# A change to a kernel

A Trainium2 kernel in raw Bass. Each change is traced through the code before it is run; then its result is given, and at the end why.

## The inputs

From the reference program:

~~~python
kernel_name = 'mk_seq_postln_d1_jaxref_r4_3487b8'
~~~

The reference program's inputs, by name, type and shape:

~~~text
L0_attn_x: float32 [8, 512, 256]
L0_attn_c_attn_w: float32 [768, 256]
L0_attn_c_attn_b: float32 [768]
L0_attn_q2l_w: float32 [32, 16]
L0_attn_q2l_b: float32 [32]
L0_attn_kv2l_w: float32 [32, 16]
L0_attn_kv2l_b: float32 [32]
L0_attn_l2o_w: float32 [16, 32]
L0_attn_l2o_b: float32 [16]
L0_attn_wqk_w: float32 [32, 32]
L0_attn_wqk_b: float32 [32]
L0_attn_cproj_w: float32 [256, 256]
L0_attn_cproj_b: float32 [256]
L0_ffn_norm_g: float32 [256]
L0_ffn_norm_b: float32 [256]
L0_ffn_slot_g: float32 [256]
L0_ffn_slot_b: float32 [256]
L0_ffn_scale: float32 [1]
L0_ffn_slot_embeds: float32 [16, 64, 256]
L0_ffn_Wg: float32 [16, 256, 512]
L0_ffn_bg: float32 [16, 512]
L0_ffn_Wu: float32 [16, 256, 512]
L0_ffn_bu: float32 [16, 512]
L0_ffn_Wd: float32 [16, 512, 256]
L0_ffn_bd: float32 [16, 256]
~~~

## The kernel

This version passes the check below. Parts that the changes do not touch are left out, as marked.

~~~python
import concourse.bass as bass
from concourse import mybir
B, T, C = 8, 512, 256
H, HD, L = 16, 16, 32
E, S, F, DO = 16, 64, 512, 256
P = 128
GH = P // L
G = H // GH
NT = T // P
NC = C // P
NS = E * S // P
NF = F // P
# ... lines 13 to 21 left out
QUAD = 4
GROUP_SLOTS = 8
SPAN = G * GROUP_SLOTS
MAX_UNITS = ((0, 0, 4), (1, 0, 4), (2, 0, 2), (2, 2, 2), (3, 0, 2), (3, 2, 2))
EXP_UNITS = ((0, 0, 2), (0, 2, 2), (1, 0, 2), (1, 2, 2), (2, 0, 4), (3, 0, 4))
# ... lines 27 to 31 left out
POOL_AT = {"sin": -27.31, "add": -23.69, "klo": -21.17, "mask": 1.94, "bias": 41.5}
SP_AT = {"xt": -66.0, "x": 31.25, "stack": -19.9, "store": 89.0}
def order(at, front=(), last=(), join=()):
    todo = []
    def add(slot, step):
        todo.append((slot + at[step[0]], len(todo), step))
    for b in range(B):
        for name in at:
            if name in ("lat", "wqk", "neg", "yT", "khi", "qhi", "y", "shuffle", "cos", "qlo", "negmax", "sin", "add", "klo", "stack", "place"):
                for g in range(G):
                    add(SPAN * b + GROUP_SLOTS * g, (name, b, g))
            elif name in ("max", "exp"):
                for g in range(G):
                    for u in range(len(MAX_UNITS)):
                        add(SPAN * b + GROUP_SLOTS * g + UNIT_SLOTS * u, (name, b, g, u))
            elif name in ("pv", "mask"):
                for g in range(G):
                    for j in range(NT):
                        add(SPAN * b + GROUP_SLOTS * g + UNIT_SLOTS * EXP_LAST[j], (name, b, g, j))
            elif name in ("seT", "seh", "sel"):
                for c in range(NC if b == 0 else 0):
                    add(0, (name, b, c))
            elif name not in ("wv", "wlat", "blat", "kvrows", "slotg", "senorm", "sestat", "sescale") or b == 0:
                add(SPAN * b, (name, b))
    attention = [step for _, _, step in sorted(todo)]
    steps, n = [], 0
    for w in range(-2, B):
        for name, ahead, *more in (last if w == B - 1 else front):
            b = ahead if name == "weight" else w + ahead
            if 0 <= b < B:
                left = join[n] if n < len(join) else 0
                while len(attention) > left:
                    steps.append(attention.pop(0))
                steps.append((name, b, *more))
                n += 1
    return steps + attention
def fills(steps):
    free, left = list(range(RING)), [0] * QUAD
    slot_of, turn_of = {}, {}
    last = max(n for n, s in enumerate(steps) if s[0] in MISC_STEPS + ("pv",))
    for n, s in enumerate(steps):
        if n == last:
            free.insert(0, RING)
        if s[0] in PAIR_STEPS:
            r = free.pop(0)
            free.append(r)
# ... lines 78 to 105 stand in the diff
    ALU, ACT, AX = mybir.AluOpType, mybir.ActivationFunctionType, mybir.AxisListType
    pe_steps = order(PE_AT, PE_FRONT, PE_LAST, PE_JOIN)
    slot_of, turn_of, FILLS = fills(pe_steps)
# ... lines 109 to 111 left out
    c2_dram = nc.dram_tensor("c2_dram", (B, P, NS * T), f32).ap()
    sl_dram = nc.dram_tensor("sl_dram", (E, P, NC, B, S), f32).ap()
    KB = 1024
    at = [(nc.sbuf_base + 63) // 64 * 64]
    def place(name, shape, dt, offset=None):
        size = 2 if dt == bf16 else 4
        for n in shape[1:]:
            size *= n
        size = (size + 31) // 32 * 32
        base = at[0] if offset is None else offset
        if offset is None:
            at[0] += size
        assert base + size <= nc.sbuf_usable_end, (name, base + size)
        return nc.alloc_sbuf_tensor_at(name, shape, dt, offset=base)
    ident = place("ident", [P, P], f32)
    rowsum_r = place("rowsum_r", [P, B, NT], f32)
    const_end = at[0]
    ng = place("ng", [P, NC], f32)
    nb_ = place("nb_", [P, NC], f32)
# ... lines 131 to 141 left out
    lat = place("lat", [P, 2, T], f32)
# ... lines 143 to 166 left out
    blat = place("blat", [P, 2, G], f32)
    cpb = place("cpb", [P, C], f32)
    negmax_at = at[0]
    negmax = place("negmax", [P, G, 2, GH, NT], f32)
    zeros = place("zeros", [P, GH, NT], f32)
    mx = place("mx", [P, G, GH, NT], f32)
# ... lines 173 to 177 left out
    sg = place("sg", [P, NC], f32)
    sb_ = place("sb_", [P, NC], f32)
    ss = place("ss", [P, 1], f32)
# ... lines 181 to 189 stand in the diff
    kvr = place("kvr", [L, P], f32)
    l2r = place("l2r", [L, P], f32)
    l2b = place("l2b", [1, P], f32)
# ... lines 193 to 201 left out
    se = place("se", [P, NS, C], f32, temp_at + 18 * KB)
    seT = place("seT", [P, NC, E * S], f32, temp_at + 26 * KB)
    at[0] = attn_at
    z = [place(f"z{i + 1}", [P, NT, C], f32) for i in range(2)]
    zh = [place(f"zh{i}", [P, NT, C], f32r) for i in range(2)]
    zl = [place(f"zl{i}", [P, NT, C], f32r) for i in range(2)]
    xn = place("xn", [P, NC, T], f32)
    xnh = place("xnh", [P, NC, T], f32r)
    xnl = place("xnl", [P, NC, T], f32r)
    s1s, c1, dh, dl = [], [], [], []
# ... lines 212 to 220 left out
    e2 = [place(f"e2{i}", [P, 2, T], f32) for i in range(4)]
# ... lines 222 to 225 left out
    sls = [place(f"sls{i}", [P, NC, 512], f32) for i in range(2)]
# ... lines 227 to 262 left out
    c2 = [place(f"c2{i}", [P, NS, T], f32, raw_at[i]) for i in range(2)]
# ... lines 264 to 270 left out
    ring = [nc.alloc_psum_tensor(f"ring{r}", [P, 2, 512], f32) for r in range(RING)]
    tail = nc.alloc_psum_tensor("tail", [P, 2, 512], f32)
    misc, ybank = tail[:, 0, :], tail[:, 1, :]
    pairs = ring + [tail]
    sem = nc.alloc_semaphore
# ... lines 276 to 280 left out
    pair_filled = [sem(f"pair_filled{r}") for r in range(QUAD)]
    pair_drained = [sem(f"pair_drained{r}") for r in range(QUAD)]
    misc_filled, misc_drained = sem("misc_filled"), sem("misc_drained")
    y_filled, y_drained = sem("y_filled"), sem("y_drained")
# ... lines 285 to 288 left out
    stacked = [sem(f"stacked{g}") for g in range(G)]
    max_placed = [sem(f"max_placed{g}") for g in range(G)]
    neg_ready = sem("neg_ready")
    masked = sem("masked")
    ln_ready, applied = sem("ln_ready"), sem("applied")
    x1_stored, z_stored = sem("x1_stored"), sem("z_stored")
# ... lines 295 to 302 stand in the diff
    bias_loaded = [sem(f"bias_loaded{i}") for i in range(2)]
    w_high, w_low, w_low_pool = sem("w_high"), sem("w_low"), sem("w_low_pool")
    gated, hid_high, hid_low = sem("gated"), sem("hid_high"), sem("hid_low")
    down_filled, down_drained = sem("down_filled"), sem("down_drained")
    eo_placed = [sem(f"eo_placed{i}") for i in range(2)]
    c2_loaded = [[sem(f"c2_loaded{i}_{k}") for k in range(NS // 2)] for i in range(2)]
# ... lines 309 to 313 left out
    def slot(step):
        return slot_of[step]
    def fill_count(step, done=1):
        return turn_of[step] + done
    def misc_count(step, done=1):
        return misc_no[step] + done
    def last_read(engine, g):
        read = ("exp", B - 1, g, len(EXP_UNITS) - 1)
        engine.wait_ge(pair_filled[slot(read)], fill_count(read))
    def group(b, g, done=1):
        return b * G + g + done
    def bcast(ap, shape):
        return ap.to_broadcast(shape)
# ... lines 327 to 344 left out
    def gu_count(p, i, f, done=1):
# ... lines 346 to 352 left out
        nc.tensor.matmul(dst, lh, rh, start=first, stop=False)
        nc.tensor.matmul(dst, ll, rh, start=False, stop=False)
        return nc.tensor.matmul(dst, lh, rl, start=False, stop=last)
    def fp(ap):
        return ap.bitcast(f32)
# ... lines 358 to 365 left out
    with nc.Block() as block:
        @block.sync
        def _(sp):
# ... lines 369 to 389 left out
            def load_weight(p, i, k):
                e = 2 * p + i
                dst, src = (
# ... lines 393 to 402 left out
            for st in order(SP_AT, SP_FRONT, SP_LAST, SP_JOIN):
# ... lines 404 to 413 left out
                elif name == "stack":
                    g, src = st[2], stg[st[2] % 2]
                    sp.wait_ge(misc_drained, misc_count(("wqk", b, g)))
                    sp.wait_ge(k_low, group(b, g))
                    if b:
                        done = ("exp", b - 1, g, len(EXP_UNITS) - 1)
# ... lines 420 to 424 left out
                    )):
                        for h in range(GH):
                            rows = slice(h * L, (h + 1) * L)
# ... lines 428 to 432 left out
                elif name == "z":
                    if b < 2:
                        for read in (("lat", B - 1, G - 1), ("v", B - 1)):
                            sp.wait_ge(pair_filled[slot(read)], fill_count(read))
                        load_z(b)
                    else:
                        sp.wait_ge(pair_filled[slot(("zT", b - 2))], fill_count(("zT", b - 2)))
                        sp.wait_ge(z_low, b - 1)
# ... lines 441 to 447 left out
                elif name == "c2":
                    n = st[2]
                    sp.wait_ge(pair_drained[slot(st)], fill_count(st))
                    sp.dma_start(c2_dram[b, :, 2 * n * T:2 * (n + 1) * T], c2s[n][:, :, :]).then_inc(c2_stored[n], 16)
                elif name == "weight":
                    if st == ("weight", 0, 1):
                        read = ("s1", B - 1, NT - 1)
# ... lines 455 to 462 stand in the diff
                    sp.wait_ge(pair_drained[slot(st)], fill_count(st))
                    for d in range(NC):
                        dst = sl_dram[h * (E // 2):(h + 1) * (E // 2), :, d, b, :].rearrange("e p s -> p e s")
                        sp.dma_start(dst, sls[h][:, d, :].rearrange("p (e s) -> p e s", s=S)).then_inc(sl_stored[h], 16)
# ... lines 467 to 483 left out
            sp.wait_ge(sl_stored[1], B * NC * 16)
# ... lines 485 to 539 left out
        def _(pool):
            nc.gpsimd.memset(ident[:, :], 0.0).then_inc(pool_ready, 1)
# ... lines 542 to 546 left out
            for m in (ident, identb):
# ... lines 548 to 554 left out
            nc.gpsimd.memset(fp(qks[KS_ROWS:KS_ROWS + 2, :, 1, :, :]), 1.0).then_inc(pool_ready, 1)
            pool.wait_ge(pool_ready, POOL_SETUP)
            pool.wait_ge(setup_dve, GBD_DVE)
            g3 = gbd[:, :].rearrange("p (h o) -> p h o", o=HD)
            nc.gpsimd.affine_select(out=g3, in_=g3, compare_op=ALU.is_ge, fill=0.0, base=0,
                                    pattern=[[-HD, P // HD], [0, HD]], channel_multiplier=1).then_inc(gbd_masked, 1)
            pool.wait_ge(gbd_masked, 1)
# ... lines 562 to 568 stand in the diff
                    pool.wait_ge(shuffled, group(b, g))
                    nc.gpsimd.tensor_tensor(out=rot[:, :, :], in0=rot[:, :, :], in1=sin2, op=ALU.mult).then_inc(sined, 1)
                elif name == "add":
                    g = st[2]
                    pool.wait_ge(sined, group(b, g))
                    pool.wait_ge(cosed, group(b, g))
                    nc.gpsimd.tensor_tensor(out=rope[:, :, :], in0=rope[:, :, :], in1=rot[:, :, :], op=ALU.add).then_inc(roped, 1)
                elif name == "klo":
                    g = st[2]
                    pool.wait_ge(k_high, group(b, g))
                    nc.gpsimd.tensor_tensor(out=stg[g % 2][:, 3, :], in0=rope[:, 1, :], in1=fp(stg[g % 2][:, 2, :]),
                                            op=ALU.subtract).then_inc(k_low, 1)
                elif name == "mask":
                    g, j = st[2:]
                    for u, unit in enumerate(EXP_UNITS):
                        if unit[0] == j:
                            done = ("exp", b, g, u)
                            pool.wait_ge(pair_drained[slot(done)], fill_count(done))
                    m = pt[j % 2][:, :, 0:P]
                    nc.gpsimd.affine_select(out=m, in_=m, compare_op=ALU.is_ge, fill=0.0, base=0,
                                            pattern=[[0, GH], [1, P]], channel_multiplier=-1).then_inc(masked, 1)
                elif name == "bias":
                    if b == 0:
                        pool.wait_ge(in_tail, IN_TAIL * 16)
# ... lines 593 to 602 stand in the diff
                nc.gpsimd.tensor_tensor(out=wul[i][:, :, :], in0=wu[i][:, :, :], in1=fp(wuh[i][:, :, :]), op=ALU.subtract).then_inc(w_low_pool, 1)
            def expert(p, i, more):
                if more:
                    split_low(p + i, 1 - i)
                for f in range(NF):
                    n = (2 * p + i) * NF + f
                    pool.wait_ge(hid_high, n + 1)
                    nc.gpsimd.tensor_tensor(out=hl[:, f, :], in0=hid[f % 2][:, :], in1=fp(hh[:, f, :]), op=ALU.subtract).then_inc(hid_low, 1)
# ... lines 611 to 618 left out
        def _(act):
# ... lines 620 to 624 left out
            ):
                act.dma_start(dst, src).then_inc(landed, 16)
# ... lines 627 to 631 left out
            for st in order(ACT_AT, ACT_FRONT, ACT_LAST, ACT_JOIN):
                name, b = st[:2]
                if st in slot_of:
                    tile = pairs[slot(st)]
                    full, empty = pair_filled[slot(st)], pair_drained[slot(st)]
# ... lines 637 to 649 left out
                elif name == "wlat":
                    for w in range(2):
                        act.wait_ge(lat_made, w + 1)
                        for odd in range(2):
                            src = ring[1 + w][:, odd, :].rearrange("p (c m l) -> p c m l", c=NC, m=NC)
# ... lines 655 to 661 left out
                elif name == "seT":
                    c = st[2]
                    act.wait_ge(full, fill_count(st))
                    nc.scalar.activation(seT[:, c, :].rearrange("p (k s) -> p k s", k=2), tile[:, :, :], ACT.Identity,
                                         bias=sb_[:, c:c + 1], scale=sg[:, c:c + 1]).then_inc(empty, 1)
                elif name == "seh":
                    c = st[2]
                    done = ("seT", b, c)
# ... lines 670 to 682 left out
                elif name == "neg":
# ... lines 684 to 687 left out
                    if b:
                        done = ("exp", b - 1, g, len(EXP_UNITS) - 1)
# ... lines 690 to 697 left out
                elif name == "y":
                    g = st[2]
                    act.wait_ge(y_filled, group(b, g))
                    if group(b, g, 0):
                        read = ("yT", b, g - 1) if g else ("yT", b - 1, G - 1)
                        act.wait_ge(misc_filled, misc_count(read))
                    nc.scalar.activation(ys[:, :], ybank[:, :], ACT.Copy).then_inc(y_drained, 1)
                elif name == "yTT":
                    act.wait_ge(full, fill_count(st))
                    if b:
                        read = ("cproj", b - 1)
                        act.wait_ge(pair_filled[slot(read)], fill_count(read))
                    nc.scalar.activation(yT_[:, :, :], tile[:, :, :], ACT.Copy).then_inc(empty, 1)
                elif name == "apply":
                    act.wait_ge(ln_ready, b + 1)
                    act.wait_ge(x1_stored, b * 16)
                    for w, dst in enumerate((x1, x[b % 2])):
                        for t in range(NT):
                            last = nc.scalar.activation(dst[:, t, :], x[b % 2][:, t, :], ACT.Identity, bias=nmean[:, w, t:t + 1], scale=ny[:, w, t:t + 1])
                    last.then_inc(applied, 1)
                elif name == "xn":
                    act.wait_ge(pair_drained[slot(("zT", b))], fill_count(("zT", b)))
                    if b:
                        for t in range(NT):
                            read = ("s1", b - 1, t)
                            act.wait_ge(pair_filled[slot(read)], fill_count(read))
                    nc.scalar.activation(xnh[:, :, :], xn[:, :, :], ACT.Copy).then_inc(xn_high, 1)
                elif name == "zh":
                    act.wait_ge(z_loaded[b % 2], (b // 2 + 1) * 16)
                    if b >= 2:
                        read = ("slots", b - 2, 1)
                        act.wait_ge(pair_filled[slot(read)], fill_count(read))
                    nc.scalar.activation(zh[b % 2][:, :, :], z[b % 2][:, :, :], ACT.Copy).then_inc(z_high, 1)
                elif name == "s1":
                    n = st[2]
                    act.wait_ge(s1_max, b * NT + n + 1)
                    if (b, n) == (0, 0):
                        act.wait_ge(cosed, B * G)
                        act.wait_ge(roped, B * G)
                        act.wait_ge(k_low, B * G)
                        act.wait_ge(misc_filled, misc_count(("wqk", B - 1, G - 1)))
                        for g in range(G):
                            act.wait_ge(stacked[g], B * 3 * GH * 16)
# ... lines 741 to 771 stand in the diff
                    act.wait_ge(c2_stored[n], b * 16)
                    if b == 0 and n < 2:
                        last_read(act, 0)
                    elif b == 0:
                        act.wait_ge(y_filled, B * G)
# ... lines 777 to 782 stand in the diff
                if f == 0:
                    act.wait_ge(bias_loaded[i], (p + 1) * 32)
                nc.scalar.activation(gate[f % 2][:, :], ring[gu_slot(i, f)][:, 0, :], ACT.Gelu, bias=bias_e[i][:, f:f + 1]).then_inc(gated, 1)
            def hid_split(p, i, f):
# ... lines 787 to 789 left out
                nc.scalar.activation(hh[:, f, :], hid[f % 2][:, :], ACT.Copy).then_inc(hid_high, 1)
# ... lines 791 to 829 left out
        def _(dve):
# ... lines 831 to 848 left out
            def blink(ins):
                chain[0] += 1
                ins.then_inc(dve_chain, 1)
                dve.wait_ge(dve_chain, chain[0])
# ... lines 853 to 859 left out
            for st in order(DVE_AT, DVE_FRONT, DVE_LAST, DVE_JOIN):
# ... lines 861 to 924 left out
                elif name == "shuffle":
                    g = st[2]
                    src = ("lat", b, g)
# ... lines 928 to 930 left out
                elif name == "cos":
                    g, src = st[2], ("lat", b, st[2])
                    dve.wait_ge(pair_drained[slot(src)], fill_count(src))
                    dve.wait_ge(k_low, group(b, g, 0))
                    if group(b, g, 0):
                        read = ("wqk", b, g - 1) if g else ("wqk", b - 1, G - 1)
# ... lines 937 to 949 left out
                elif name == "negmax":
                    g = st[2]
                    for r in range(QUAD):
                        done = [fill_count(s) for s in (("max", b, g, u) for u in range(len(MAX_UNITS))) if slot(s) == r]
# ... lines 954 to 959 left out
                elif name == "yT":
                    g = st[2]
                    dve.wait_ge(misc_filled, misc_count(st))
                    if b and g == 0:
                        read = ("yTT", b - 1)
# ... lines 965 to 974 left out
                elif name == "ln":
                    src = ("cproj", b)
                    dve.wait_ge(pair_drained[slot(src)], fill_count(src))
# ... lines 978 to 985 left out
                    blink(nc.vector.tensor_scalar(out=nv[:, 1, :], in0=meanvar[:, 0:NT, 1], scalar1=1.0 + EPS, scalar2=EPS * EPS,
                                                  op0=ALU.mult, op1=ALU.add))
                    rsqrt_of(blink, nv[:, :, :], ny[:, :, :], nt_[:, :, :])
                    nc.vector.scalar_tensor_tensor(out=nmean[:, :, :], in0=bcast(meanvar[:, 0:NT, 0].unsqueeze(1), [P, 2, NT]), scalar=-1.0,
                                                   in1=ny[:, :, :], op0=ALU.mult, op1=ALU.mult).then_inc(ln_ready, 1)
                elif name == "zT":
                    dve.wait_ge(full, fill_count(st))
# ... lines 993 to 995 left out
                    for c in range(NC):
                        last = nc.vector.tensor_scalar(out=xn[:, c, :], in0=tile[:, c, :], scalar1=ng[:, c:c + 1], scalar2=nb_[:, c:c + 1],
                                                       op0=ALU.mult, op1=ALU.add)
                    last.then_inc(empty, 1)
                elif name == "xn":
                    dve.wait_ge(xn_high, b + 1)
                    nc.vector.tensor_tensor(out=xnl[:, :, :], in0=xn[:, :, :], in1=fp(xnh[:, :, :]), op=ALU.subtract).then_inc(xn_low, 1)
                elif name == "s1":
# ... lines 1004 to 1040 stand in the diff
                    dve.wait_ge(sl_stored[h], b * NC * 16)
# ... lines 1042 to 1050 stand in the diff
            assert chain[0] == CHAIN, chain[0]
            def hidden(p, i, f):
                n = (2 * p + i) * NF
                dve.wait_ge(gated, n + f + 1)
                dve.wait_ge(hid_low, n + max(f - 1, 0))
                nc.vector.scalar_tensor_tensor(out=hid[f % 2][:, :], in0=ring[gu_slot(i, f)][:, 1, :], scalar=bias_e[i][:, NF + f:NF + f + 1],
                                               in1=gate[f % 2][:, :], op0=ALU.add, op1=ALU.mult).then_inc(gu_drained[gu_slot(i, f)], 1)
            def drain_down(p, i, tile=tail):
                dve.wait_ge(down_filled, 2 * p + i + 1)
                dve.wait_ge(eo_placed[i], p * 32)
                for m in range(2):
                    last = nc.vector.tensor_tensor(out=est[i][:, 2 * m:2 * m + 2, :], in0=tile[:, m, :].rearrange("p (q o) -> p q o", q=2),
                                                   in1=bcast(bdb[i][:, :].unsqueeze(1), [P, 2, DO]), op=ALU.add)
# ... lines 1064 to 1123 left out
        def _(pe):
            pe.wait_ge(in_lat, IN_LAT * 16)
            nc.tensor.matmul(ring[0][:, 0, 0:P], kvr[:, :], l2r[:, :], start=True, stop=True).then_inc(gbd_made, 1)
            for w in range(2):
                for g in range(G):
                    rows, m = slice(g % 2 * 64, g % 2 * 64 + 64), 2 * w + g // 2
                    for c in range(NC):
                        dst = ring[1 + w][:, g % 2, (c * NC + g // 2) * P:(c * NC + g // 2 + 1) * P]
# ... lines 1132 to 1139 left out
            for st in pe_steps:
# ... lines 1141 to 1245 left out
                elif name == "cproj":
                    src = ("yTT", b)
                    pe.wait_ge(pair_drained[slot(src)], fill_count(src))
# ... lines 1249 to 1254 left out
                    last.then_inc(full, 1)
                elif name == "zT":
                    pe.wait_ge(z_loaded[b % 2], (b // 2 + 1) * 16)
                    for c in range(NC):
                        for t in range(NT):
                            last = nc.tensor.transpose(tile[:, c, t * P:(t + 1) * P], z[b % 2][:, t, c * P:(c + 1) * P], ident[:, :])
                    last.then_inc(full, 1)
                elif name == "s1":
# ... lines 1263 to 1267 left out
                    rows = slice(t * P, (t + 1) * P)
                    for k in range(2):
                        cols = slice(k * 512, (k + 1) * 512)
# ... lines 1271 to 1292 stand in the diff
                    if n == 0:
                        for t in range(NT):
                            src = ("s1", b, t)
                            pe.wait_ge(pair_drained[slot(src)], fill_count(src))
                    for k in range(2):
                        for t in range(NT):
                            last = nc.tensor.transpose(tile[:, k, t * P:(t + 1) * P], c1[b % 2][:, t, (2 * n + k) * P:(2 * n + k + 1) * P], ident[:, :])
# ... lines 1300 to 1308 stand in the diff
                        for t in range(NT):
                            last = mm3(tile[:, d, :], zh[b % 2][:, t, d * P:(d + 1) * P], zl[b % 2][:, t, d * P:(d + 1) * P], dh[h][:, t, :], dl[h][:, t, :],
                                       t == 0, t == NT - 1)
                    last.then_inc(full, 1)
            def gate_up(p, i, f):
                r = gu_slot(i, f)
                pe.wait_ge(gu_drained[r], gu_count(p, i, f, 0))
                if first(p) and i * NF + f < RING:
                    pe.wait_ge(pair_drained[r], FILLS[r])
# ... lines 1318 to 1320 left out
                cols = slice(f * P, (f + 1) * P)
                for k, (wh, wlo) in enumerate(((wgh[i], wgl[i]), (wuh[i], wul[i]))):
                    for c in range(NC):
                        last = mm3(ring[r][:, k, :], wh[:, c, cols], wlo[:, c, cols], slh[i][:, c, :], sll[i][:, c, :], c == 0, c == NC - 1)
                last.then_inc(gu_filled[r], 1)
            def down_step(p, i, tile=tail):
# ... lines 1327 to 1330 left out
                if first(p) and i == 0:
                    pe.wait_ge(pair_drained[RING], FILLS[RING])
                for m in range(B // 2):
                    rows = slice(m * P, (m + 1) * P)
# ... lines 1335 to 1423 left out
~~~

## The check

Each version is built for the chip and then run in the instruction-level simulator with its race detector on. The run must end, and the outputs must be finite and agree with the reference within bounds. A version can fail by a data race, a semaphore race, a deadlock, NaN or inf, wrong values, a read of memory that it has not written, or a refusal by the build. The simulator fills memory that was never written with NaN and refuses most reads of bytes that still belong to an earlier tile. The race detector takes semaphore waits and drains, with what follows from them, as order. Queue order serves between TensorE's matmuls and transposes, except in the row-tile case below; on another engine it does not order a compute instruction's write after an earlier compute instruction's read, whatever the distance. It also counts as data races, when nothing orders them, two engines on one PSUM bank and 32-partition quadrant, reads included; two matmuls from different row tiles of one tiling mode into one bank and quadrant; and two Pool instructions in which different Q7 cores both read or both write the same 16 partitions, the cores being counted from each operand's start partition. A wait on an engine's compute instruction covers its earlier compute instructions. Most reads of SBUF or PSUM bytes last written under another tensor's name are refused, padding included.

## Change 1, to the kernel above

~~~diff
--- before.py
+++ after.py
@@ -78,28 +78,29 @@
             slot_of[s], turn_of[s] = r, left[r]
             left[r] += 1
     return slot_of, turn_of, left
-PE_FRONT = (("zT", 1), ("c2", 0, 0), ("c2", 0, 1), ("s2", 0, 0), ("s2", 0, 1), ("s2", 0, 2), ("slots", -1, 1), ("d", 0, 0),
-            ("s2", 0, 3), ("d", 0, 1), ("s1", 1, 0), ("d", 0, 2), ("s1", 1, 1), ("s1", 1, 2), ("d", 0, 3), ("s1", 1, 3),
-            ("slots", 0, 0), ("c2", 0, 2), ("c2", 0, 3))
-ACT_FRONT = (("c2", 0, 0), ("c2", 0, 1), ("xn", 1), ("s2", 0, 0), ("s2", 0, 1), ("s2", 0, 2), ("zh", 1), ("d", 0, 0), ("d", 0, 1),
-             ("s2", 0, 3), ("d", 0, 2), ("s1", 1, 0), ("s1", 1, 1), ("d", 0, 3), ("s1", 1, 2), ("s1", 1, 3), ("c2", 0, 2), ("c2", 0, 3))
-DVE_FRONT = (("zT", 1), ("s2", 0, 0), ("s2", 0, 1), ("s2", 0, 2), ("e2", 0, 0), ("xn", 1), ("e2", 0, 1), ("e2", 0, 2), ("slots", -1, 1),
-             ("s2", 0, 3), ("d", 0, 0), ("d", 0, 1), ("e2", 0, 3), ("s1", 1, 0), ("d", 0, 2), ("s1", 1, 1), ("s1", 1, 2), ("d", 0, 3),
-             ("s1", 1, 3), ("slots", 0, 0), ("rows", 1))
+PE_FRONT = (("topT", 0), ("zT", 1), ("c2", 0, 0), ("c2", 0, 1), ("topB", 0), ("sumT", -1, 1), ("slots", -1, 1), ("sumB", -1, 1),
+            ("c2", 0, 2), ("c2", 0, 3), ("s1", 1, 0), ("s1", 1, 1), ("s1", 1, 2), ("s1", 1, 3), ("sumT", 0, 0), ("slots", 0, 0), ("sumB", 0, 0))
+ACT_FRONT = (("c2", 0, 0), ("c2", 0, 1), ("xn", 1), ("e", 0, 0), ("e", 0, 1), ("sumB", -1, 1), ("c2", 0, 2), ("c2", 0, 3), ("e", 0, 2),
+             ("s1", 1, 0), ("e", 0, 3), ("s1", 1, 1), ("zh", 1), ("s1", 1, 2), ("s1", 1, 3), ("sumB", 0, 0))
+DVE_FRONT = (("topT", 0), ("zT", 1), ("sub", 0, 0), ("sub", 0, 1), ("xn", 1), ("sub", 0, 2), ("sub", 0, 3), ("sumT", -1, 1),
+             ("slots", -1, 1), ("s1", 1, 0), ("s1", 1, 1), ("s1", 1, 2), ("sumT", 0, 0), ("s1", 1, 3), ("slots", 0, 0), ("rows", 1))
+POOL_FRONT = (("lo", 0, 0), ("lo", 0, 1), ("sum", 0, 0), ("lo", 0, 2), ("lo", 0, 3), ("sum", 0, 1), ("zl", 1))
 SP_FRONT = (("c2", 0, 0), ("c2", 0, 1), ("slots", -1, 1), ("z", 2), ("slots", 0, 0), ("c2", 0, 2), ("c2", 0, 3))
-PE_LAST = (("s2", 0, 0), ("s2", 0, 1), ("s2", 0, 2), ("slots", -1, 1), ("d", 0, 0), ("s2", 0, 3), ("d", 0, 1), ("d", 0, 2), ("slots", 0, 0),
-           ("d", 0, 3), ("c2", 0, 0), ("c2", 0, 1), ("c2", 0, 2), ("c2", 0, 3), ("slots", 0, 1))
-ACT_LAST = (("s2", 0, 0), ("s2", 0, 1), ("s2", 0, 2), ("d", 0, 0), ("s2", 0, 3), ("d", 0, 1), ("d", 0, 2), ("weight", 0, 1), ("d", 0, 3),
-            ("weight", 0, 2), ("weight", 0, 3), ("c2", 0, 0), ("c2", 0, 1), ("c2", 0, 2), ("c2", 0, 3), ("weight", 0, 0))
-DVE_LAST = (("s2", 0, 0), ("s2", 0, 1), ("s2", 0, 2), ("e2", 0, 0), ("e2", 0, 1), ("slots", -1, 1), ("s2", 0, 3), ("d", 0, 0), ("e2", 0, 2),
-            ("d", 0, 1), ("e2", 0, 3), ("d", 0, 2), ("slots", 0, 0), ("d", 0, 3), ("weight", 0, 1), ("weight", 0, 3), ("weight", 0, 0), ("slots", 0, 1))
+PE_LAST = (("topT", 0), ("c2", 0, 0), ("c2", 0, 1), ("topB", 0), ("sumT", -1, 1), ("slots", -1, 1), ("sumB", -1, 1), ("c2", 0, 2), ("c2", 0, 3),
+           ("sumT", 0, 0), ("slots", 0, 0), ("sumB", 0, 0), ("sumT", 0, 1), ("slots", 0, 1), ("sumB", 0, 1))
+ACT_LAST = (("c2", 0, 0), ("c2", 0, 1), ("e", 0, 0), ("e", 0, 1), ("sumB", -1, 1), ("e", 0, 2), ("c2", 0, 2), ("c2", 0, 3), ("e", 0, 3),
+            ("weight", 0, 1), ("sumB", 0, 0), ("weight", 0, 2), ("weight", 0, 3), ("sumB", 0, 1), ("weight", 0, 0))
+DVE_LAST = (("topT", 0), ("sub", 0, 0), ("sub", 0, 1), ("sub", 0, 2), ("sub", 0, 3), ("sumT", -1, 1), ("slots", -1, 1),
+            ("sumT", 0, 0), ("weight", 0, 1), ("slots", 0, 0), ("sumT", 0, 1), ("weight", 0, 3), ("weight", 0, 0), ("slots", 0, 1))
+POOL_LAST = (("lo", 0, 0), ("lo", 0, 1), ("sum", 0, 0), ("lo", 0, 2), ("lo", 0, 3), ("sum", 0, 1))
 SP_LAST = (("weight", 0, 1), ("weight", 0, 2), ("weight", 0, 3), ("slots", -1, 1), ("slots", 0, 0), ("weight", 0, 0), ("weight", 1, 0),
            ("c2", 0, 0), ("c2", 0, 1), ("c2", 0, 2), ("c2", 0, 3), ("slots", 0, 1))
-PE_JOIN = (55, 28, 28, 23, 23, 18, 18, 18, 17, 17, 14, 12, 12, 12, 5, 3, 3, 1, 1)
-ACT_JOIN = (29, 23, 18, 18, 15, 14, 12, 12, 12, 11, 10, 10, 9, 9, 8, 8, 3, 2, 1, 1, 1, 1, 1, 1, 1, 1, 1, 1, 1, 1, 1, 1, 1, 1)
-DVE_JOIN = (21, 16, 9, 8, 6, 6, 5, 5, 5, 5, 5, 5, 5, 5, 5, 5, 5, 4, 4, 3, 3, 2, 2, 2, 1)
-SP_JOIN = (6, 5, 2, 2, 1, 1, 1, 1, 1, 1)
-PAIR_STEPS = ("lat", "max", "exp", "v", "yTT", "cproj", "wv", "seT", "zT", "s1", "s2", "d", "c2", "slots")
+PE_JOIN = ()
+ACT_JOIN = ()
+DVE_JOIN = ()
+SP_JOIN = ()
+POOL_JOIN = ()
+PAIR_STEPS = ("lat", "max", "exp", "v", "yTT", "cproj", "wv", "seT", "zT", "s1", "topT", "topB", "sumT", "sumB", "c2", "slots")
 MISC_STEPS = ("wqk", "neg", "yT")
 def block_kernel(nc, a, out):
     f32, f32r, bf16, i32 = mybir.dt.float32, mybir.dt.float32r, mybir.dt.bfloat16, mybir.dt.int32
@@ -181,9 +182,9 @@
     snv, sny, snt, snm = (place(n, [P, 8], f32) for n in ("snv", "sny", "snt", "snm"))
     m1 = place("m1", [P, 2, NT], f32)
     cs = place("cs", [P, 2, NT], f32)
-    m2 = place("m2", [P, NT, 2], f32)
-    es = place("es", [P, NT, 2], f32)
-    res = place("res", [P, NT, 2], f32)
+    m2 = place("m2", [P, NS], f32)
+    es = place("es", [P, NS], f32)
+    res = place("res", [P, NS], f32)
     at[0] = temp_at
     wn = place("wn", [P, 6, C], f32)
     wl = place("wl", [P, 2, P], f32)
@@ -295,8 +296,8 @@
     dve_chain = sem("dve_chain")
     z_loaded = [sem(f"z_loaded{i}") for i in range(2)]
     z_high, z_low, xn_high, xn_low = sem("z_high"), sem("z_low"), sem("xn_high"), sem("xn_low")
-    s1_max, s2_max, rows_ready = sem("s1_max"), sem("s2_max"), sem("rows_ready")
-    e2_ready, d_high = sem("e2_ready"), sem("d_high")
+    s1_max, rows_ready = sem("s1_max"), sem("rows_ready")
+    topped, shifted, e_made, d_low, summed = (sem(n) for n in ("topped", "shifted", "e_made", "d_low", "summed"))
     c2_stored, sl_stored = [sem(f"c2_stored{k}") for k in range(4)], [sem(f"sl_stored{h}") for h in range(2)]
     waited = sem("waited")
     w_loaded = [[sem(f"w_loaded{i}_{k}") for k in range(4)] for i in range(2)]
@@ -455,8 +456,6 @@
                         sp.wait_ge(pair_filled[slot(read)], fill_count(read))
                     elif st[2] == 0:
                         sp.wait_ge(sl_stored[0], B * NC * 16)
-                        read = ("d", B - 1, 1)
-                        sp.wait_ge(pair_filled[slot(read)], fill_count(read))
                     load_weight(0, b, st[2])
                 elif name == "slots":
                     h = st[2]
@@ -562,7 +561,7 @@
             nc.gpsimd.affine_select(out=g3, in_=g3, compare_op=ALU.is_ge, fill=0.0, base=HD - 1,
                                     pattern=[[HD, P // HD], [0, HD]], channel_multiplier=-1).then_inc(gbd_masked, 1)
             pool.wait_ge(in_rope, IN_ROPE * 16)
-            for st in order(POOL_AT):
+            for st in order(POOL_AT, POOL_FRONT, POOL_LAST, POOL_JOIN):
                 name, b = st[:2]
                 if name == "sin":
                     g = st[2]
@@ -593,10 +592,26 @@
                     pool.wait_ge(x_loaded[b % 2], (b // 2 + 1) * 16)
                     nc.gpsimd.tensor_tensor(out=x[b % 2][:, :, :], in0=x[b % 2][:, :, :],
                                             in1=bcast(cpb[:, :].unsqueeze(1), [P, NT, C]), op=ALU.add).then_inc(x_biased, 1)
-            for b in range(B):
-                pool.wait_ge(z_high, b + 1)
-                nc.gpsimd.tensor_tensor(out=zl[b % 2][:, :, :], in0=z[b % 2][:, :, :], in1=fp(zh[b % 2][:, :, :]),
-                                        op=ALU.subtract).then_inc(z_low, 1)
+                elif name == "lo":
+                    u = st[2]
+                    h, rows = u // 2, slice(u % 2 * 2, u % 2 * 2 + 2)
+                    pool.wait_ge(e_made, 4 * b + u + 1)
+                    if b == 0 and u == 0:
+                        last_read(pool, 2)
+                    elif b == 0 and u == 2:
+                        pool.wait_ge(y_filled, B * G)
+                    nc.gpsimd.tensor_tensor(out=dl[h][:, rows, :], in0=e2[u][:, :, :], in1=fp(dh[h][:, rows, :]), op=ALU.subtract).then_inc(d_low, 1)
+                elif name == "sum":
+                    h = st[2]
+                    n = 4 * b + 2 * h + 2
+                    pool.wait_ge(e_made, n)
+                    nc.gpsimd.tensor_tensor(out=e2[2 * h][:, :, :], in0=e2[2 * h][:, :, :], in1=e2[2 * h + 1][:, :, :], op=ALU.add).then_inc(summed, 1)
+                    pool.wait_ge(summed, n - 1)
+                    nc.gpsimd.tensor_tensor(out=e2[2 * h][:, 0, :], in0=e2[2 * h][:, 0, :], in1=e2[2 * h][:, 1, :], op=ALU.add).then_inc(summed, 1)
+                elif name == "zl":
+                    pool.wait_ge(z_high, b + 1)
+                    nc.gpsimd.tensor_tensor(out=zl[b % 2][:, :, :], in0=z[b % 2][:, :, :], in1=fp(zh[b % 2][:, :, :]),
+                                            op=ALU.subtract).then_inc(z_low, 1)
             def split_low(p, i):
                 n = 2 * p + i
                 pool.wait_ge(w_high, n * 4 + (FIRST_SPLITS.index(2) + 1 if first(p) and i == 0 else 3))
@@ -730,7 +745,10 @@
                     nc.scalar.activation(zh[b % 2][:, :, :], z[b % 2][:, :, :], ACT.Copy).then_inc(z_high, 1)
                 elif name == "s1":
                     n = st[2]
-                    act.wait_ge(s1_max, b * NT + n + 1)
+                    if n:
+                        act.wait_ge(topped, 3 * b + n)
+                    else:
+                        act.wait_ge(s1_max, b + 1)
                     if (b, n) == (0, 0):
                         act.wait_ge(cosed, B * G)
                         act.wait_ge(roped, B * G)
@@ -741,31 +759,36 @@
                     elif (b, n) == (1, 0):
                         last_read(act, G - 1)
                         act.wait_ge(y_filled, B * G)
+                    elif b >= 2 and n == 0:
+                        read = ("topB", b - 2)
+                        act.wait_ge(pair_drained[slot(read)], fill_count(read))
                     nc.scalar.activation(s1s[b % 2][:, n, :].rearrange("p (k s) -> p k s", k=2), tile[:, :, :], ACT.Copy)
                     nc.scalar.activation(c1[b % 2][:, n, :].rearrange("p (k s) -> p k s", k=2), tile[:, :, :], ACT.Exp,
                                          bias=m1[:, b % 2, n:n + 1], accum_out=cs[:, b % 2, n:n + 1]).then_inc(empty, 1)
-                elif name == "s2":
-                    n = st[2]
-                    act.wait_ge(s2_max, b * NT + n + 1)
+                elif name == "e":
+                    u = st[2]
+                    h, rows = u // 2, slice(u % 2 * 2, u % 2 * 2 + 2)
+                    if u < 3:
+                        act.wait_ge(shifted, 3 * b + u + 1)
+                    else:
+                        act.wait_ge(pair_drained[slot(("topB", b))], fill_count(("topB", b)))
+                    if b:
+                        read = ("slots", b - 1, h)
+                        act.wait_ge(pair_filled[slot(read)], fill_count(read))
+                    elif u == 0:
+                        last_read(act, 1)
+                    elif u == 2:
+                        act.wait_ge(y_filled, B * G)
+                    nc.scalar.activation(dh[h][:, rows, :], e2[u][:, :, :], ACT.Exp)
+                    nc.scalar.activation(e2[u][:, :, :], e2[u][:, :, :], ACT.Exp).then_inc(e_made, 1)
+                elif name == "sumB":
+                    h = st[2]
+                    act.wait_ge(full, fill_count(st))
+                    act.wait_ge(sl_stored[h], b * NC * 16)
                     if b == 0:
-                        last_read(act, n // 2)
-                    for k in range(2):
-                        done = nc.scalar.activation(e2[n][:, k, :], tile[:, k, :], ACT.Exp, bias=m2[:, n, k:k + 1],
-                                                    accum_out=es[:, n, k:k + 1])
-                    done.then_inc(empty, 1)
-                elif name == "d":
-                    n = st[2]
-                    act.wait_ge(full, fill_count(st))
-                    if b:
-                        read = ("slots", b - 1, n // 2)
+                        read = ("cproj", B - 1)
                         act.wait_ge(pair_filled[slot(read)], fill_count(read))
-                    elif n < 2:
-                        last_read(act, 1)
-                    else:
-                        act.wait_ge(y_filled, B * G)
-                    dst = dh[n // 2][:, :, n % 2 * 256:n % 2 * 256 + 256].rearrange("p n (k s) -> p k n s", k=2)
-                    for k in range(2):
-                        nc.scalar.activation(dst[:, k], tile[:, k, :].rearrange("p (n s) -> p n s", n=NT), ACT.Copy).then_inc(d_high, 1)
+                    nc.scalar.activation(sls[h][:, 1, :], tile[:, 0, :], ACT.Copy).then_inc(empty, 1)
                 elif name == "c2":
                     n = st[2]
                     act.wait_ge(full, fill_count(st))
@@ -777,6 +800,9 @@
                         act.wait_ge(misc_filled, misc_count(("yT", B - 1, G - 1)))
                     nc.scalar.activation(c2s[n][:, :, :], tile[:, :, :], ACT.Copy).then_inc(empty, 1)
                 elif name == "weight":
+                    if st == ("weight", 0, 1):
+                        read = ("topB", B - 2)
+                        act.wait_ge(pair_drained[slot(read)], fill_count(read))
                     split_high(0, b, st[2])
             def gelu(p, i, f):
                 act.wait_ge(gu_filled[gu_slot(i, f)], gu_count(p, i, f))
@@ -1003,38 +1029,46 @@
                 elif name == "s1":
                     n = st[2]
                     dve.wait_ge(full, fill_count(st))
-                    nc.vector.tensor_reduce(out=m1[:, b % 2, n:n + 1], in_=tile[:, :, :], axis=AX.XY, op=ALU.max, negate=True).then_inc(s1_max, 1)
+                    last = nc.vector.tensor_reduce(out=m1[:, b % 2, n:n + 1], in_=tile[:, :, :], axis=AX.XY, op=ALU.max, negate=True)
+                    if n == 0:
+                        last.then_inc(s1_max, 1)
+                    else:
+                        most = xn[:, :, :].rearrange("p c t -> p (c t)")
+                        if n == 1:
+                            src = ("s1", b, 0)
+                            dve.wait_ge(pair_drained[slot(src)], fill_count(src))
+                        else:
+                            dve.wait_ge(topped, 3 * b + n - 1)
+                        nc.vector.tensor_tensor(out=most, in0=s1s[b % 2][:, 0, :] if n == 1 else most, in1=tile[:, :, :].rearrange("p k s -> p (k s)"),
+                                                op=ALU.max).then_inc(topped, 1)
                 elif name == "rows":
                     for t in range(NT):
                         done = ("s1", b, t)
                         dve.wait_ge(pair_drained[slot(done)], fill_count(done))
                     nc.vector.reciprocal(rowsum_r[:, b, :], cs[:, b % 2, :]).then_inc(rows_ready, 1)
-                elif name == "s2":
-                    n = st[2]
+                elif name == "topT":
                     dve.wait_ge(full, fill_count(st))
-                    nc.vector.tensor_reduce(out=m2[:, n, :], in_=tile[:, :, :], axis=AX.X, op=ALU.max, negate=True).then_inc(s2_max, 1)
-                elif name == "e2":
-                    n = st[2]
-                    src = ("s2", b, n)
-                    dve.wait_ge(pair_drained[slot(src)], fill_count(src))
-                    blink(nc.vector.reciprocal(res[:, n, :], es[:, n, :]))
-                    for k in range(2):
-                        last = nc.vector.tensor_scalar(out=e2[n][:, k, :], in0=e2[n][:, k, :], scalar1=res[:, n, k:k + 1],
-                                                       scalar2=None, op0=ALU.mult)
-                    last.then_inc(e2_ready, 1)
-                elif name == "d":
-                    n = st[2]
-                    dve.wait_ge(d_high, 2 * (b * NT + n + 1))
-                    if b == 0 and n < 2:
-                        last_read(dve, 2)
-                    elif b == 0:
-                        dve.wait_ge(y_filled, B * G)
-                    cols = slice(n % 2 * 256, n % 2 * 256 + 256)
-                    for k in range(2):
-                        last = nc.vector.tensor_tensor(out=dl[n // 2][:, :, cols].rearrange("p n (k s) -> p k n s", k=2)[:, k],
-                                                       in0=tile[:, k, :].rearrange("p (n s) -> p n s", n=NT),
-                                                       in1=fp(dh[n // 2][:, :, cols]).rearrange("p n (k s) -> p k n s", k=2)[:, k], op=ALU.subtract)
-                    last.then_inc(empty, 1)
+                    nc.vector.tensor_reduce(out=m2[:, :], in_=tile[:, :, :].rearrange("p k (j q) -> p (k j) q", q=P), axis=AX.X, op=ALU.max,
+                                            negate=True).then_inc(empty, 1)
+                elif name == "sub":
+                    u = st[2]
+                    h, rows = u // 2, slice(u % 2 * 2, u % 2 * 2 + 2)
+                    src = ("topB", b)
+                    if u == 0:
+                        dve.wait_ge(pair_filled[slot(src)], fill_count(src))
+                    if b == 0 and u % 2 == 0:
+                        last_read(dve, h)
+                    elif u % 2 == 0:
+                        read = ("sumT", b - 1, h)
+                        dve.wait_ge(pair_filled[slot(read)], fill_count(read))
+                    nc.vector.tensor_tensor(out=e2[u][:, :, :], in0=s1s[b % 2][:, rows, h * 512:(h + 1) * 512],
+                                            in1=bcast(pairs[slot(src)][:, h, :].unsqueeze(1), [P, 2, 512]),
+                                            op=ALU.add).then_inc(shifted if u < 3 else pair_drained[slot(src)], 1)
+                elif name == "sumT":
+                    n = slice(st[2] * 4, st[2] * 4 + 4)
+                    dve.wait_ge(full, fill_count(st))
+                    blink(nc.vector.tensor_reduce(out=es[:, n], in_=tile[:, 0, :].rearrange("p (j q) -> p j q", q=P), axis=AX.X, op=ALU.add))
+                    nc.vector.reciprocal(res[:, n], es[:, n]).then_inc(empty, 1)
                 elif name == "slots":
                     h = st[2]
                     dve.wait_ge(full, fill_count(st))
@@ -1042,9 +1076,13 @@
                     if b == 0:
                         read = ("cproj", B - 1)
                         dve.wait_ge(pair_filled[slot(read)], fill_count(read))
+                    dve.wait_ge(pair_drained[slot(("sumB", b, h))], fill_count(("sumB", b, h)))
                     for d in range(NC):
-                        last = nc.vector.tensor_scalar(out=sls[h][:, d, :], in0=tile[:, d, :], scalar1=ng[:, d:d + 1], scalar2=nb_[:, d:d + 1],
-                                                       op0=ALU.mult, op1=ALU.add)
+                        last = nc.vector.scalar_tensor_tensor(out=sls[h][:, d, :], in0=tile[:, d, :], scalar=ng[:, d:d + 1], in1=sls[h][:, 1, :],
+                                                              op0=ALU.mult, op1=ALU.mult)
+                    blink(last)
+                    for d in range(NC):
+                        last = nc.vector.tensor_scalar(out=sls[h][:, d, :], in0=sls[h][:, d, :], scalar1=nb_[:, d:d + 1], scalar2=None, op0=ALU.add)
                     last.then_inc(empty, 1)
                 elif name == "weight":
                     split_low(0, b, st[2])
@@ -1271,22 +1309,30 @@
                         for c in range(NC):
                             last = mm3(tile[:, k, :], xnh[:, c, rows], xnl[:, c, rows], seh[:, c, cols], sel_[:, c, cols], c == 0, c == NC - 1)
                     last.then_inc(full, 1)
-                elif name == "s2":
-                    n = st[2]
-                    if n == 0:
-                        for t in range(NT):
-                            src = ("s1", b, t)
-                            pe.wait_ge(pair_drained[slot(src)], fill_count(src))
-                    for k in range(2):
-                        for t in range(NT):
-                            last = nc.tensor.transpose(tile[:, k, t * P:(t + 1) * P], s1s[b % 2][:, t, (2 * n + k) * P:(2 * n + k + 1) * P], ident[:, :])
-                    last.then_inc(full, 1)
-                elif name == "d":
-                    n = st[2]
-                    pe.wait_ge(e2_ready, b * NT + n + 1)
-                    for k in range(2):
-                        for t in range(NT):
-                            last = nc.tensor.transpose(tile[:, k, t * P:(t + 1) * P], e2[n][:, k, t * P:(t + 1) * P], ident[:, :])
+                elif name == "topT":
+                    pe.wait_ge(topped, 3 * b + 3)
+                    most = xn[:, :, :].rearrange("p c t -> p (c t)")
+                    for n in range(NS):
+                        last = nc.tensor.transpose(tile[:, n // 4, n % 4 * P:(n % 4 + 1) * P], most[:, n * P:(n + 1) * P], ident[:, :])
+                    last.then_inc(full, 1)
+                elif name == "topB":
+                    src = ("topT", b)
+                    pe.wait_ge(pair_drained[slot(src)], fill_count(src))
+                    for n in range(NS):
+                        last = nc.tensor.transpose(tile[:, n // 4, n % 4 * P:(n % 4 + 1) * P], bcast(m2[:, n:n + 1], [P, P]), ident[:, :])
+                    last.then_inc(full, 1)
+                elif name == "sumT":
+                    h = st[2]
+                    pe.wait_ge(summed, 4 * b + 2 * h + 2)
+                    for j in range(4):
+                        last = nc.tensor.transpose(tile[:, 0, j * P:(j + 1) * P], e2[2 * h][:, 0, j * P:(j + 1) * P], ident[:, :])
+                    last.then_inc(full, 1)
+                elif name == "sumB":
+                    h = st[2]
+                    src = ("sumT", b, h)
+                    pe.wait_ge(pair_drained[slot(src)], fill_count(src))
+                    for j in range(4):
+                        last = nc.tensor.transpose(tile[:, 0, j * P:(j + 1) * P], bcast(res[:, 4 * h + j:4 * h + j + 1], [P, P]), ident[:, :])
                     last.then_inc(full, 1)
                 elif name == "c2":
                     n = st[2]
@@ -1300,9 +1346,7 @@
                     last.then_inc(full, 1)
                 elif name == "slots":
                     h = st[2]
-                    for n in (2 * h, 2 * h + 1):
-                        src = ("d", b, n)
-                        pe.wait_ge(pair_drained[slot(src)], fill_count(src))
+                    pe.wait_ge(d_low, 4 * b + 2 * h + 2)
                     if h == 0:
                         pe.wait_ge(z_low, b + 1)
                     for d in range(NC):
~~~

### Trace

1. The hunks in order.
- Step tables: PE, ACT, DVE FRONT and LAST drop "s2", "d", "e2" and gain "topT", "topB", "sumT", "sumB", "sub", "e". POOL tables are new. All JOIN tuples are empty. PAIR_STEPS changes.
- `m2`, `es`, `res` go from [P, NT, 2] to [P, NS], 8 floats each way.
- Semaphores: `s2_max`, `e2_ready`, `d_high` go; `topped`, `shifted`, `e_made`, `d_low`, `summed` come.
- SP "weight" loses its wait on ("d", B-1, 1).
- Pool gains "lo" (writes `dl`), "sum" (adds in place in `e2`) and "zl".
- ACT: new "s1" waits; "e" writes `dh` and `e2`; "sumB" writes `sls[h][:, 1, :]`.
- DVE: "s1" keeps a running max in `xn`; "topT", "sub", "sumT" are new; "slots" multiplies by `sls[h][:, 1, :]`.
- PE: transposes of `xn`, `m2`, `e2`, `res`; "slots" waits on `d_low`.

2. Empty JOINs give `left = 0`, so each engine issues all attention steps before its first front step. With NT = 4, NC = 2, NS = 8, w = -2 gives only SP ("z", 0). On PE, w = -1 gives zT0 and s1(0, 0..3); w = 0 gives topT0, zT1, c2(0,0), c2(0,1), topB0, and so on.

3. Counts.
- `topped`: 3 a batch (n = 1, 2, 3). ACT waits `3*b + n`, PE topT waits `3*b + 3`: 3 for b = 0, 24 for b = 7.
- `s1_max`: one a batch, waited at `b + 1`.
- `shifted`: 3 a batch; u = 3 increments `pair_drained` of topB, which ACT e(b,3) waits on.
- `e_made`, `d_low`, `summed`: 4 a batch. sum(0,0) has n = 2, raises `summed` to 1, waits 1, raises it to 2; PE sumT(0,0) waits 2. sum(7,1) has n = 32 and ends at 32.
Each semaphore has one producing engine and the totals meet the waits.

4. Is there a cycle over PSUM pairs? RING is defined in lines left out; `pairs = ring + [tail]` and QUAD = 4 semaphores bound it at 3. With a rotation of 3 at w = 0: topT0 A, zT1 B, c2 C, c2 A, topB0 B, c2(0,2) C, c2(0,3) A, s1(1,0) B. The fill s1(1,0) needs topB0 drained, that is DVE sub(0,3). The sub steps wait on the topB0 fill and on attention counts, all issued earlier on PE. At w = 1, sub(1,2) waits sumT(0,1) filled, which needs Pool sum(0,1) from w = 0, and s1(2,0) stands later on PE. No cycle appears; the point where `tail` joins `free` cannot be computed.

5. Operands. The DVE max has `in0` in SBUF and `in1` in PSUM, and "sub" has `s1s` in SBUF with a broadcast PSUM pair: one PSUM input each, the limit the Trainium skill, PSUM — Partial Sum Buffer, gives. Pool touches `dl`, `e2`, `dh`, `z`, all SBUF. The transposes of `bcast(m2[:, n:n + 1], [P, P])` use a free step of 0; the Trainium skill does not say whether the build takes this for TensorE, so this stays open, first met at topB0.

6. PSUM tile of "s1", read by DVE and ACT. For n = 0 ACT waits `s1_max`, raised by the only DVE read. For n = 1..3 ACT waits `topped`, raised by the second DVE read, which covers the reduce before it. The two engines never overlap on the bank.

7. `xn` as the running max. DVE s1(b,1) writes it. Earlier readers: ACT "xn" (covered, since DVE "xn" waited `xn_high`) and DVE "xn" itself. That read raises `xn_low`; the PE "s1" waits are in lines left out, so the link to `full` is not shown. Next writer: DVE zT(b+1). It follows DVE topT(b), which ran `dve.wait_ge(full, fill_count(st))`, so the PE transposes of `most` are complete, and these had waited `topped` at 3b+3. This side closes.

8. `e2[u]` on ACT: `activation(dh[h][:, rows, :], e2[u], Exp)` reads `e2[u]`, and the next instruction, `activation(e2[u], e2[u], Exp)`, writes it with no wait between. The check states that queue order does not order a write after an earlier read off TensorE. The second instruction does read each element before writing it, yet nothing printed orders its write after the first instruction's read. This pair first runs at e(0,0), w = 0: a race by the stated rule.

9. `e2[2h]` on Pool. lo(0,0) reads `e2[0]` in `in0=e2[u][:, :, :]` and raises `d_low`. lo(0,1) follows, reading `e2[1]`. sum(0,0) then writes `out=e2[2 * h][:, :, :]`, which is `e2[0]`. Its only wait is `pool.wait_ge(e_made, n)` with n = 2. `e_made` comes from ACT e(0,1), which waited on `shifted` and knows nothing of lo(0,0). No Pool wait on `d_low` is printed; `pool.wait_ge(summed, n - 1)` comes after the write. So the write after read on `e2[0]` is unordered on every schedule, and likewise lo(b,2) against sum(b,1) on `e2[2]`, for b = 0 to 7.

10. `sls[h]` in DVE "slots". d = 0 reads `in1=sls[h][:, 1, :]` and writes `sls[h][:, 0, :]`; d = 1 writes `sls[h][:, 1, :]`. `blink(last)` stands after the loop, so the d = 1 write follows the d = 0 read by queue order alone. A third pair of the same kind, first at slots(0,0), later than steps 8 and 9. The first read is written by ACT sumB under the name `sls`, ordered by the `pair_drained` wait on ("sumB", b, h).

11. Reuse of `e2[1]` by sub(b,1): sub(b,0) waited on sumT(b-1,0) filled, which follows `summed` at 4(b-1)+2; that Pool instruction covers the earlier lo and sum reads. Reuse of `dh` by e(b,u): the wait on slots(b-1,h) filled follows `d_low`, so the Pool reads are covered too.

12. `m2` and `res`. topT(b+1) rewrites `m2` after its own fill, which comes behind topB(b) on PE, so the wait covers that read. `res` is rewritten by sumT(b+1,h) in the same way, behind sumB(b,h). `es` is read by the reciprocal after `blink`.

13. Values. `m2` is the negated max over all 512 tokens per slot column, broadcast back by topB and added in "sub". `dh + dl` holds the exponentials, and the reciprocal of the token sum is applied per column in "slots" before `nb_`. The formula is consistent with the earlier one.

14. Removed waits. SP no longer waits for ("d", B-1, 1) before load_weight k = 0; what that weight buffer overlays is in lines left out.

15. Weighing. A refusal of the step-0 transpose operand would come first but is not shown by any printed line. Counts and slot order show no deadlock before w = 0. The unordered writes after reads on `e2`, on ACT at e(0,0) and on Pool at sum(0,0), hold on every schedule and come before the one on `sls`. The forecast is a data race on `e2[0]` in batch 0.

Verdict before the run: it fails with a data race (chance of passing: 6 in 100).

### Result

The version passed the check.

## Why change 1 passed

A near version failed with a data race:

~~~text
PsumBankConflict: PSUM bank conflict (core 0): Activation READ(tail) and the earlier DVE READ(tail) both use PSUM bank 6, partitions 0-31, and nothing orders them: the earlier instruction is DVE instruction #668 and engine Activation is only synchronized with DVE instructions through #667.
Prior Instruction I-5429 : DVE TensorTensor wait:S[pair_drained2]>=148 out=[dt.float32@xn_135_set:[[1024, 128], [1, 1024]]] in=[dt.float32@s1s0_138_set:[[4096, 128], [1, 1024]], dt.float32@tail_set:[[1024, 128], [1, 1024]]] op=AluOpType.max  update:S[topped]++1
[cut]
~~~

From that version to this one:

~~~diff
--- before.py
+++ after.py
@@ -746,5 +746,8 @@
                 elif name == "s1":
                     n = st[2]
-                    act.wait_ge(s1_max, b * NT + n + 1)
+                    if n:
+                        act.wait_ge(topped, 3 * b + n)
+                    else:
+                        act.wait_ge(s1_max, b + 1)
                     if (b, n) == (0, 0):
                         act.wait_ge(cosed, B * G)
@@ -761,6 +764,4 @@
                         act.wait_ge(pair_drained[slot(read)], fill_count(read))
                     nc.scalar.activation(s1s[b % 2][:, n, :].rearrange("p (k s) -> p k s", k=2), tile[:, :, :], ACT.Copy)
-                    if n:
-                        act.wait_ge(topped, 3 * b + n)
                     nc.scalar.activation(c1[b % 2][:, n, :].rearrange("p (k s) -> p k s", k=2), tile[:, :, :], ACT.Exp,
                                          bias=m1[:, b % 2, n:n + 1], accum_out=cs[:, b % 2, n:n + 1]).then_inc(empty, 1)
@@ -1029,6 +1030,8 @@
                     n = st[2]
                     dve.wait_ge(full, fill_count(st))
-                    nc.vector.tensor_reduce(out=m1[:, b % 2, n:n + 1], in_=tile[:, :, :], axis=AX.XY, op=ALU.max, negate=True).then_inc(s1_max, 1)
-                    if n:
+                    last = nc.vector.tensor_reduce(out=m1[:, b % 2, n:n + 1], in_=tile[:, :, :], axis=AX.XY, op=ALU.max, negate=True)
+                    if n == 0:
+                        last.then_inc(s1_max, 1)
+                    else:
                         most = xn[:, :, :].rearrange("p c t -> p (c t)")
                         if n == 1:
~~~

The tightest place is the "s1" PSUM tile. For n = 1..3 DVE now reads it twice: the `tensor_reduce` into `m1`, then the `ALU.max` into `xn`. ACT reads it too. The Trainium skill, PSUM — Partial Sum Buffer, states that two engines on one bank and quadrant collide, read against read included, and the message applies the same rule.

In the near version ACT waited on `s1_max`, raised by the reduce, ran its `ACT.Copy` of `tile`, and waited on `topped` only afterwards. The message names I-5429, the DVE max with inputs `s1s0` and `tail`, the form of n = 1. It is DVE #668, while ACT was ordered only through #667, likely the reduce.

This version puts `act.wait_ge(topped, 3 * b + n)` ahead of both ACT reads, so both DVE reads have ended. For n = 0 the reduce is the only DVE read, and `s1_max` at `b + 1` covers it.

The same-engine writes on `e2` and `sls` were not reported. Each writer also reads the bytes it writes, so the detector likely exempts in-place updates. This is inferred from the result and the code; it disagrees with the check's wording. On the chip: not run.

The trace in hindsight. Steps 8, 9 and 10 went wrong, and step 15's forecast, which rests on them, with them. Step 8 noted "The second instruction does read each element before writing it" and still ended "a race by the stated rule". All three writers are in place: `activation(e2[u], e2[u])`, `out=e2[2 * h]` with `in0=e2[2 * h]`, and d = 1 with `in1=sls[h][:, 1, :]`. The trace assumed unchecked that the rule covers that form. The passing kernel prints it in ACT "apply": w = 0 reads `x[b % 2][:, t, :]`, and w = 1 rewrites it in place with no wait between. No step visited that.

Step 4 is false on the rotation. With empty JOINs `free.insert(0, RING)` falls within the attention steps, so four pairs rotate, and s1(1,1), not s1(1,0), reuses topB0's pair. The message shows "s1" on `tail`. Step 6 was right; the run closed step 5, since the build took the broadcast operand.

To carry over. Before calling a same-engine write after a read a race, check whether the writer also reads those bytes and whether the passing kernel holds that same in-place pair without a wait. When a change adds a second DVE read of a PSUM tile that ACT reads after DVE, check that ACT's first read waits on the last DVE read.
